# A change to a kernel

A Trainium2 kernel in raw Bass. Each change is traced through the code before it is run; then its result is given, and at the end why.

## The inputs

From the reference program:

~~~python
kernel_name = 'mk_conv_seq_d2_conv_nchw384_r4_2826e3'
~~~

The reference program's inputs, by name, type and shape:

~~~text
x: float32 [16, 96, 56, 56]
L0_conv_dw_w: float32 [96, 1, 7, 7]
L0_conv_dw_b: float32 [96]
L0_conv_ln_w: float32 [96]
L0_conv_ln_b: float32 [96]
L0_conv_w1: float32 [96, 384]
L0_conv_b1: float32 [384]
L0_conv_grn_gamma: float32 [384]
L0_conv_grn_beta: float32 [384]
L0_conv_w2: float32 [384, 96]
L0_conv_b2: float32 [96]
L1_conv_weight: float32 [96, 1, 3, 3]
L1_conv_bias: float32 [96]
~~~

## The kernel

This version passes the check below.

~~~python
from contextlib import ExitStack
import numpy as np
import concourse.bass as bass
from concourse import mybir
ALU = mybir.AluOpType
ACT = mybir.ActivationFunctionType
AX = mybir.AxisListType
F32 = mybir.dt.float32
F32R = mybir.dt.float32r
BF16 = mybir.dt.bfloat16
I32 = mybir.dt.int32
U32 = mybir.dt.uint32
NIMG, C, H, W = 16, 96, 56, 56
HID = 4 * C
HW = H * W
PAIR = 2 * W
NPAIR = H // 2
JP = NPAIR + 1
CB = 4
RUN = 4 * W
NRUN = H // 4
CR = CB * NRUN
CM = 2 * CR
NI2 = NIMG // 2
IG = 4
G = NIMG // IG
NBATCH = C // CB
NBODY = NBATCH // 2
HALO = 2
SLOTS = NPAIR + 2 * HALO
NPIX = NIMG * NPAIR
NCOL = NIMG * JP
LSTEP = 64
TW = 2 * LSTEP
LPAD = LSTEP
CH = 448
NCH = HW // CH
MT = HID // 128
FIX = 65536.0
AHEAD = ((0, 1), (2,), (3,), ())
LN_EPS = 1e-6
GRN_EPS = 1e-6
SQ_SPLIT = 4
SQ_WIDE = SQ_SPLIT * CH
Z_USES = ((NCH + 1) // 2, NCH // 2)
LEAD = 2
BLEAD = 1
def need(eng, sem, value):
    if isinstance(value, int) and value <= 0:
        return
    eng.wait_ge(sem, value)
def forwards(v, n):
    (part, (bank, _), (step, _)) = v.ap
    return bass.AP(tensor=v.tensor, offset=v.offset + LSTEP - 1,
                   ap=[part, [LSTEP, n], [bank, 2], [-1, W]])
def z_slot(p, t):
    return 2 * p + t % 2
def build(nc, x, dw_w, dw_b, ln_w, ln_b, w1, b1, grn_gamma, grn_beta, w2, b2, cw, cb, out):
    y_dram = nc.dram_tensor("y_scratch", (NIMG, C, H, W), F32)
    z_dram = nc.dram_tensor("z_scratch", (NIMG, C, H, W), F32)
    st_dram = nc.dram_tensor("stats_scratch", (2, NIMG, HW), F32)
    KA, KC = 4, 2
    lines_a = nc.dram_tensor("lines_a", (LPAD + C * TW * KA + TW + LPAD,), F32)
    lines_c = nc.dram_tensor("lines_c", (LPAD + C * TW * KC + TW + LPAD,), F32)
    with ExitStack() as ctx:
        def sb(name, shape, dt=F32):
            return ctx.enter_context(nc.sbuf_tensor(name, shape, dt))
        def sem(name):
            return ctx.enter_context(nc.semaphore(name))
        ident = sb("ident", [128, 128])
        ones = sb("ones", [128, 128])
        pick = sb("pick", [2, C], F32R)
        halves = sb("halves", [128, MT])
        bias_a = sb("bias_a", [TW, C])
        bias_c = sb("bias_c", [TW, C])
        rk = sb("rk", [TW, C])
        ck = sb("ck", [TW, C])
        w1h = sb("w1h", [C, HID], F32R)
        w1l = sb("w1l", [C, HID], F32R)
        b1t = sb("b1t", [128, MT])
        b1g = sb("b1g", [128, MT])
        w2r = sb("w2r", [128, MT, C])
        w2s = sb("w2s", [128, 2, MT, C])
        gam = sb("gam", [128, MT])
        bet = sb("bet", [128, MT])
        lnw = sb("lnw", [C, 1])
        lnb = sb("lnb", [C, 1])
        b2c = sb("b2c", [C, 1])
        cvec = sb("cvec", [C, 1])
        ss = sb("ss", [128, 2, MT, 2])
        ss3 = sb("ss3", [128, MT])
        gx = sb("gx", [128, MT])
        gsum = sb("gsum", [128, 1])
        gden = sb("gden", [128, 1])
        grec = sb("grec", [128, 1])
        gnx = sb("gnx", [128, MT])
        gsc = sb("gsc", [128, MT])
        ARENA, ARENA_R = 28672, 18816
        arena = sb("arena", [128, ARENA])
        arena_r = sb("arena_r", [128, ARENA_R], F32R)
        class Carve:
            def __init__(self, region, limit):
                self.region, self.limit, self.at = region, limit, 0
            def __call__(self, parts, *dims):
                size = int(np.prod(dims))
                v = self.region[0:parts, self.at:self.at + size]
                self.at += size
                assert self.at <= self.limit, self.at
                if len(dims) > 1:
                    names = "abcdef"[:len(dims)]
                    v = v.rearrange(f"p ({' '.join(names)}) -> p {' '.join(names)}",
                                    **{n: d for n, d in zip(names[1:], dims[1:])})
                return v
        conv, conv_r = Carve(arena, ARENA), Carve(arena_r, ARENA_R)
        xin = conv(CM, 2, NI2, RUN)
        toep = conv(PAIR, 2, CB, KA * TW)
        toep_h = conv_r(PAIR, 2, CB, KA * TW)
        toep_l = conv_r(PAIR, 2, CB, KA * TW)
        xt_h = conv_r(PAIR, 2, CB, SLOTS, NIMG)
        xt_l = conv_r(PAIR, 2, CB, SLOTS, NIMG)
        yt = conv(TW, 2, NI2, 2, 2, CB * NRUN)
        ost = conv(CM, 2, NI2, RUN)
        mean = conv(TW, NPIX)
        m2 = conv(TW, NPIX)
        dev = conv(TW, NPIX)
        dsq = conv(TW, 2, NPIX)
        rstd = conv(TW, NPIX)
        var = conv(TW, NPIX)
        root = conv(TW, NPIX)
        rstd_in = conv(TW, NPIX)
        res1 = conv(IG * NPAIR, G * PAIR)
        wa = conv(C, 49)
        wc = conv(C, 9)
        wc1 = conv(C, 9)
        wc2 = conv(C, 9)
        wc3 = conv(C, 9)
        la = conv(C, KA * TW)
        lc = conv(C, KC * TW)
        w1r = conv(C, HID)
        w1g = conv(C, HID)
        zrow = conv(1, TW + LPAD)
        bq = [conv(TW, C) for _ in range(3)]
        stb = conv_r(IG * NPAIR, 2, G * PAIR)
        mlp, mlp_r = Carve(arena, ARENA), Carve(arena_r, ARENA_R)
        yraw = mlp_r(C, 2, HW).bitcast(F32)
        rows = mlp_r(2, 2, HW)
        yh = mlp_r(C, HW)
        yl = mlp_r(C, HW)
        ct = mlp(C, 2, CH)
        xr = mlp(C, HW)
        hid = mlp(128, 2, MT, HW)
        vt = mlp(C, 2, CH)
        rt = mlp(C, 2, CH).bitcast(I32)
        dt = mlp(C, 2, CH)
        zt = mlp(C, 4, CH)
        sqd = mlp(128, SQ_WIDE // 2).bitcast(BF16)
        BANK = 512
        psum = ctx.enter_context(nc.psum_tensor("psum", [128, 8, BANK], F32))
        bank = [psum[:, i, :] for i in range(8)]
        p_in, p_conv = bank[0:2], bank[2:4]
        p_back = [psum[:, 4:6, :], psum[:, 6:8, :]]
        p_stat = psum[:, 0:2, :]
        p_h, p_rstd, p_o = bank[0:3], bank[3:5], bank[6:8]
        p_grn = [b[:, CH:CH + MT] for b in p_o]
        small_in = sem("small_in")
        dw_in = sem("dw_in")
        consts = sem("consts")
        prep = sem("prep")
        dve_chain = sem("dve_chain")
        halo = sem("halo")
        lines_made = sem("lines_made")
        lines_out = sem("lines_out")
        w1_made = sem("w1_made")
        b1_mm = sem("b1_mm")
        b1_made = sem("b1_made")
        stages = {k: {n: sem(f"{k}_{n}") for n in ("x0", "x1", "t0", "t1", "st0", "st1", "th", "tl", "tin", "xh", "xt",
                                                   "conv", "yt", "back", "out")} for k in "ac"}
        wel = sem("wel")
        m2_done = sem("m2_done")
        var_ready = sem("var_ready")
        root_ready = sem("root_ready")
        stat_in = sem("stat_in")
        stat_t = sem("stat_t")
        stat_split = sem("stat_split")
        stat_out = sem("stat_out")
        y_in = [sem("y_in0"), sem("y_in1")]
        x_in = [sem(f"x_in{t}") for t in range(NCH)]
        r_in = [sem("r_in0"), sem("r_in1")]
        bc_done = sem("bc_done")
        scale_done = sem("scale_done")
        yh_ready = sem("yh_ready")
        yn_ready = sem("yn_ready")
        xc_ready = sem("xc_ready")
        h_done = sem("h_done")
        gelu_done = sem("gelu_done")
        sq_act = sem("sq_act")
        ss_ready = sem("ss_ready")
        gx_ready = sem("gx_ready")
        gsum_done = sem("gsum_done")
        grn_step = sem("grn_step")
        w2_ready = sem("w2_ready")
        o_done = sem("o_done")
        v_ready = sem("v_ready")
        r_ready = sem("r_ready")
        d_ready = sem("d_ready")
        z_ready = sem("z_ready")
        z_out = [sem(f"z_out{i}") for i in range(4)]
        def tile_group(v, p, s, h):
            return v[:, p, :, HALO + h:HALO + NPAIR:2, IG * s:IG * s + IG].rearrange("p c m i -> p i c m")
        def bank_group(s, h):
            return p_in[s % 2][0:PAIR, IG * CR * h:IG * CR * (h + 1)].rearrange("p (i c m) -> p i c m", i=IG, c=CB)
        def rows_group(p, s):
            i = IG // 2 * s
            return ost[:, p, i:i + IG // 2, :].rearrange("p i (n r w) -> p (i n) r w", r=2, w=W)
        def bodies(eng, body, peeled=1):
            for it in range(peeled):
                body(it, it == 0, False)
            with eng.Fori(peeled, NBODY - 1) as it:
                body(it, False, False)
            body(NBODY - 1, False, True)
        def steps(eng, step):
            step(0, 0)
            step(1, 1)
            step(2, 0)
            with eng.Fori(1, (NIMG - 2) // 2) as q:
                step(2 * q + 1, 1)
                step(2 * q + 2, 0)
            step(NIMG - 1, 1)
            step(NIMG, 0)
        x_v = x.rearrange("b c h w -> b c (h w)")
        y_v = y_dram.ap().rearrange("b c h w -> b c (h w)")
        z_v = z_dram.ap().rearrange("b c h w -> b c (h w)")
        out_v = out.rearrange("b c h w -> b c (h w)")
        NSMALL = 11
        block = ctx.enter_context(nc.Block())
        @block.sync
        def _(sp):
            def load_rows(S, src, b, s):
                rows_of = src.rearrange("(i g) c (m t) -> g (c m) i t", g=2, t=RUN)
                for g in range(2):
                    sp.dma_start(xin[CR * g:CR * g + CR, s, :, :], rows_of[g][bass.ds(b * CR, CR)]).then_inc(S[f"x{s}"], 16)
            sp.dma_start(wa, dw_w.rearrange("c o h w -> c (o h w)")).then_inc(dw_in, 16)
            load_rows(stages["a"], x_v, 0, 0)
            for dst, src in ((wc, cw.rearrange("c o h w -> c (o h w)")),
                             (bias_a[:, :], dw_b.rearrange("(o c) -> o c", o=1).to_broadcast([TW, C])),
                             (bq[0], cb.rearrange("(o c) -> o c", o=1).to_broadcast([TW, C])),
                             (w1r, w1),
                             (b1t[:, :], b1.rearrange("(t p) -> p t", p=128)),
                             (w2r[:, :, :], w2.rearrange("(t p) c -> p t c", p=128)),
                             (gam[:, :], grn_gamma.rearrange("(t p) -> p t", p=128)),
                             (bet[:, :], grn_beta.rearrange("(t p) -> p t", p=128)),
                             (lnw[:, :], ln_w.rearrange("(p o) -> p o", o=1)),
                             (lnb[:, :], ln_b.rearrange("(p o) -> p o", o=1)),
                             (b2c[:, :], b2.rearrange("(p o) -> p o", o=1))):
                sp.dma_start(dst, src, allow_slow_non_contiguous=True).then_inc(small_in, 16)
            def store_lines(lines, made, kt):
                end = LPAD + C * TW * kt
                sp.dma_start(lines.ap()[LPAD:end].rearrange("(c n) -> c n", c=C), made).then_inc(lines_out, 16)
                sp.dma_start(lines.ap()[0:LPAD].rearrange("(o n) -> o n", o=1), zrow[:, 0:LPAD]).then_inc(lines_out, 16)
                sp.dma_start(lines.ap()[end:end + TW + LPAD].rearrange("(o n) -> o n", o=1), zrow).then_inc(lines_out, 16)
            sp.wait_ge(lines_made, 1)
            store_lines(lines_a, la, KA)
            sp.wait_ge(lines_out, 3 * 16)
            def load_tables(S, lines, kt, buf, b, s):
                for r in range(2):
                    shifted = bass.AP(tensor=lines, offset=b * (CB * kt * TW) + LPAD + r * LSTEP - (LSTEP - 1),
                                      ap=[[1, W], [kt * TW, CB], [1, kt * TW]])
                    sp.dma_start(buf[W * r:W * r + W, s, :, 0:kt * TW], shifted).then_inc(S[f"t{s}"], 16)
            def tables_a(b, s):
                need(sp, stages["a"]["tl"], CB * (b - 1))
                load_tables(stages["a"], lines_a, KA, toep, b, s)
            def tables_c(b, s):
                need(sp, stages["c"]["conv"], CB * (b - 1))
                load_tables(stages["c"], lines_c, KC, toep_h.bitcast(F32), b, s)
            def conv_transfers(S, src, dst, tables, ahead):
                runs_of = dst.rearrange("(i g) c (m t) -> g (c m) i t", g=2, t=RUN)
                def store(b, s):
                    sp.wait_ge(S["out"], G * b + G)
                    for g in range(2):
                        sp.dma_start(runs_of[g][bass.ds(b * CR, CR)], ost[CR * g:CR * g + CR, s, :, :]).then_inc(S[f"st{s}"], 16)
                def body(it, first, last):
                    for s in range(2):
                        b = 2 * it + s
                        if not (last and s == 1):
                            need(sp, S["tin"], G * b)
                            load_rows(S, src, b + 1, 1 - s)
                            if ahead:
                                tables(b + 1, 1 - s)
                        if not ahead:
                            tables(b, s)
                        if not (isinstance(b, int) and b < 3):
                            store(b - 3, 1 - s)
                bodies(sp, body, 2)
                for b in range(NBATCH - 3, NBATCH):
                    store(b, b % 2)
            tables_a(0, 0)
            conv_transfers(stages["a"], x_v, y_v, tables_a, True)
            sp.wait_ge(lines_made, 2)
            store_lines(lines_c, lc, KC)
            for s in range(2):
                sp.wait_ge(stages["a"][f"st{s}"], 32 * NBODY)
            sp.wait_ge(lines_out, 6 * 16)
            def load_y(i, p):
                need(sp, scale_done, NCH * (i - 1))
                sp.dma_start(yraw[:, p, :], y_v[i]).then_inc(y_in[p], 16)
            def load_stats(i, p):
                need(sp, bc_done, NCH * (i - 1))
                sp.dma_start(rows[:, p, :].bitcast(F32), st_dram.ap().rearrange("q i t -> i q t")[i]).then_inc(r_in[p], 16)
            def load_x(i, t):
                need(sp, v_ready, NCH * (i - 1) + t + 1)
                sp.dma_start(xr[:, CH * t:CH * t + CH], x_v[i][:, CH * t:CH * t + CH]).then_inc(x_in[t], 16)
            def store_z(i, p, t):
                sp.wait_ge(z_ready, NCH * i + t + 1)
                sp.dma_start(z_v[i][:, CH * t:CH * t + CH], zt[:, z_slot(p, t), :]).then_inc(z_out[z_slot(p, t)], 16)
            def step(i, p, more_y=True, more_x=True):
                if more_y:
                    load_y(i + 2, p)
                    load_stats(i + 2, p)
                for t in range(NCH):
                    store_z(i - 1, 1 - p, t)
                    if more_x:
                        load_x(i, t)
            load_y(0, 0)
            load_y(1, 1)
            sp.wait_ge(wel, 3 * C)
            for t in range(NCH):
                load_x(0, t)
            sp.wait_ge(stat_split, 1)
            sp.dma_start(st_dram.ap().rearrange("q (g i) (m t) -> (i m) (q g) t", i=IG, t=PAIR),
                         stb.rearrange("p q (g t) -> p (q g) t", g=G).bitcast(F32)).then_inc(stat_out, 16)
            sp.wait_ge(stat_out, 16)
            load_stats(0, 0)
            load_stats(1, 1)
            load_y(2, 0)
            load_stats(2, 0)
            step(1, 1)
            step(2, 0)
            with sp.Fori(1, (NIMG - 4) // 2) as q:
                step(2 * q + 1, 1)
                step(2 * q + 2, 0)
            step(NIMG - 3, 1)
            step(NIMG - 2, 0, more_y=False)
            step(NIMG - 1, 1, more_y=False)
            step(NIMG, 0, more_y=False, more_x=False)
            for k in range(4):
                sp.wait_ge(z_out[k], 16 * Z_USES[k % 2] * NIMG // 2)
            load_rows(stages["c"], z_v, 0, 0)
            sp.wait_ge(halo, 2)
            conv_transfers(stages["c"], z_v, out_v, tables_c, False)
            for s in range(2):
                sp.wait_ge(stages["c"][f"st{s}"], 32 * NBODY)
        @block.gpsimd
        def _(pool):
            pool.memset(ident[:, :], 0.0).then_inc(prep, 1)
            pool.iota(rk[:, :].bitcast(I32), pattern=[[1, C]], base=1, channel_multiplier=0).then_inc(prep, 1)
            pool.memset(ones[:, :], 1.0).then_inc(consts, 1)
            pool.memset(pick[:, :].bitcast(F32), 1.0).then_inc(consts, 1)
            pool.memset(halves[:, :], 0.5).then_inc(consts, 1)
            pool.wait_ge(prep, 2)
            pool.affine_select(out=ident[:, :], in_=ident[:, :], compare_op=ALU.not_equal, fill=1.0,
                               base=0, pattern=[[-1, 128]], channel_multiplier=1).then_inc(consts, 1)
            A = stages["a"]
            pool.wait_ge(halo, 1)
            def table_low(b, s, p):
                pool.wait_ge(A["th"], CB * b + s + 1)
                need(pool, A["conv"], CB * (b - 2) + s + 1)
                pool.tensor_tensor(toep_l[:, p, s, :], toep[:, p, s, :], toep_h[:, p, s, :].bitcast(F32), ALU.subtract).then_inc(A["tl"], 1)
            for s in range(CB):
                table_low(0, s, 0)
            def add(it, first, last):
                for k in range(2 * CB):
                    p, s = divmod(k, CB)
                    b = 2 * it + p
                    n = CB * b + s
                    if not (last and p == 1):
                        for q in AHEAD[s]:
                            table_low(b + 1, q, 1 - p)
                    pool.wait_ge(wel, 3 * n + 3)
                    need(pool, m2_done, n)
                    pool.tensor_tensor(m2, m2, dsq[:, k % 2, :], ALU.add).then_inc(m2_done, 1)
            bodies(pool, add)
            pool.wait_ge(stages["a"]["conv"], C)
            def low(i, p, t):
                n = NCH * i + t
                pool.wait_ge(yh_ready, n + 1)
                need(pool, h_done, MT * (n + 1 - NCH))
                pool.tensor_tensor(yl[:, CH * t:CH * t + CH], ct[:, (t + p) % 2, :], yh[:, CH * t:CH * t + CH].bitcast(F32),
                                   ALU.subtract).then_inc(yn_ready, 1)
            def step(i, p):
                fixed = isinstance(i, int)
                for t in range(NCH):
                    if t == NCH - 1 and not (fixed and i == NIMG):
                        pool.wait_ge(ss_ready, i + 1)
                        pool.tensor_tensor(gx[:, :], ss3[:, :], halves[:, :], ALU.pow).then_inc(gx_ready, 1)
                    if not (fixed and i >= NIMG - 1):
                        low(i + 1, 1 - p, t)
            for t in range(NCH):
                low(0, 0, t)
            steps(pool, step)
        @block.tensor
        def _(pe):
            pe.wait_ge(consts, 4)
            def bias_products():
                pe.wait_ge(small_in, 16 * NSMALL)
                pe.wait_ge(w1_made, 1)
                for t in range(MT):
                    nc.tensor.matmul(bank[6][:, t:t + 1], w1r[:, 128 * t:128 * t + 128], lnb[:, :], start=True, stop=True)
                nc.tensor.matmul(bank[6][0:C, LSTEP:LSTEP + HID], ones[0:C, 0:C], w1g, start=True, stop=True)
                for t in range(MT):
                    mm = nc.tensor.matmul(bank[7][0:C, 0:1], w2r[:, t, :], bet[:, t:t + 1], start=(t == 0), stop=(t == MT - 1))
                mm.then_inc(b1_mm, 1)
            def conv_stage(S, kt, slot0, parts, between=None):
                def tin(b, s, p):
                    n = G * b + s
                    if s == 0:
                        pe.wait_ge(S[f"x{p}"], 16 * (b - p) + 32)
                    need(pe, S["xt"], n - 1)
                    for h in range(2):
                        for i in range(IG // 2):
                            at = CM * (IG // 2 * h + i)
                            mm = nc.tensor.transpose(p_in[s % 2][0:PAIR, at:at + CM],
                                                     xin[:, p, IG // 2 * s + i, PAIR * h:PAIR * h + PAIR], ident[0:CM, 0:CM])
                    mm.then_inc(S["tin"], 1)
                def convolve(b, s, p, then_back):
                    n = CB * b + s
                    if s == 0:
                        if S is stages["a"]:
                            pe.wait_ge(S["tl"], CB * b + CB)
                        else:
                            pe.wait_ge(S[f"t{p}"], 16 * (b - p) + 32)
                        pe.wait_ge(S["xt"], G * b + G)
                    need(pe, S["yt"], n - 1)
                    todo = [(k, w, v) for k in range(kt) for w, v in parts]
                    for n, (k, w, v) in enumerate(todo):
                        if then_back and n == len(todo) - 1:
                            back_waits(b - 1, s)
                        mm = nc.tensor.matmul(p_conv[s % 2][:, 0:NCOL], w[:, p, s, TW * k:TW * k + TW],
                                              v[:, p, s, slot0 + k:slot0 + k + JP, :].rearrange("p j i -> p (j i)"),
                                              start=(n == 0), stop=(n == len(todo) - 1))
                    mm.then_inc(S["conv"], 1)
                def back_waits(b, s):
                    if s == 0:
                        pe.wait_ge(S["yt"], CB * b + CB)
                    need(pe, S["out"], G * b + s - 1)
                    if between and isinstance(b, int) and (b, s) == (0, 1):
                        pe.wait_ge(b1_made, 2)
                def back(b, s, p):
                    for n in range(IG):
                        i, h = divmod(n, 2)
                        i += IG // 2 * s
                        for r in range(2):
                            q = LSTEP * (1 - r)
                            mm = nc.tensor.transpose(p_back[s % 2][0:CM, 1 - r, LSTEP * n:LSTEP * n + LSTEP],
                                                     yt[q:q + LSTEP, p, i, (h + 1 - r) % 2].rearrange("p g m -> p (g m)"),
                                                     ident[q:q + LSTEP, q:q + LSTEP])
                    mm.then_inc(S["back"], 1)
                for s in range(G):
                    tin(0, s, 0)
                def body(it, first, last):
                    for p in range(2):
                        b = 2 * it + p
                        if between and first and p == 1:
                            between()
                        for s in range(G):
                            if not (last and p == 1):
                                for q in AHEAD[s]:
                                    tin(b + 1, q, 1 - p)
                            convolve(b, s, p, not (first and p == 0))
                            if not (first and p == 0):
                                back(b - 1, s, 1 - p)
                bodies(pe, body)
                for s in range(G):
                    back_waits(NBATCH - 1, s)
                    back(NBATCH - 1, s, 1)
            conv_stage(stages["a"], KA, 0, ((toep_h, xt_h), (toep_h, xt_l), (toep_l, xt_h)), bias_products)
            pe.wait_ge(stages["a"]["out"], C)
            pe.wait_ge(stat_in, 1)
            for g in range(G):
                for r in range(2):
                    a = LSTEP * (1 - r)
                    mm = nc.tensor.transpose(p_stat[0:IG * NPAIR, 1 - r, LSTEP * g:LSTEP * g + LSTEP],
                                             rstd_in[a:a + LSTEP, IG * NPAIR * g:IG * NPAIR * (g + 1)], ident[a:a + LSTEP, a:a + LSTEP])
            mm.then_inc(stat_t, 1)
            pe.wait_ge(stat_split, 1)
            def bcast(i, p, t):
                if t == 0:
                    pe.wait_ge(r_in[p], 8 * (i - p) + 16)
                need(pe, scale_done, NCH * i + t - 1)
                nc.tensor.matmul(p_rstd[(t + p) % 2][0:C, 0:CH], pick[:, :], rows[:, p, CH * t:CH * t + CH], start=True, stop=True).then_inc(bc_done, 1)
            def up(i, p, t):
                pe.wait_ge(yn_ready, NCH * i + t + 1)
                for m in range(MT):
                    need(pe, gelu_done, MT * (NCH * i + t) + m + 1 - MT)
                    w, cols = slice(128 * m, 128 * m + 128), slice(CH * t, CH * t + CH)
                    nc.tensor.matmul(p_h[m][:, 0:CH], w1h[:, w], yh[:, cols], start=True, stop=False)
                    nc.tensor.matmul(p_h[m][:, 0:CH], w1h[:, w], yl[:, cols], start=False, stop=False)
                    nc.tensor.matmul(p_h[m][:, 0:CH], w1l[:, w], yh[:, cols], start=False, stop=True).then_inc(h_done, 1)
            def down(i, p, t):
                if t == 0:
                    pe.wait_ge(w2_ready, i + 1)
                need(pe, v_ready, NCH * i + t - 1)
                k = (t + p) % 2
                for m in range(MT):
                    mm = nc.tensor.matmul(p_o[k][0:C, 0:CH], w2s[:, p, m, :], hid[:, p, m, CH * t:CH * t + CH],
                                          start=(m == 0), stop=(m == MT - 1))
                mm.then_inc(o_done, 1)
            def step(i, p):
                fixed = isinstance(i, int)
                head, tail = fixed and i == 0, fixed and i == NIMG
                ahead = not (fixed and i >= NIMG - 1)
                for t in range(NCH + LEAD):
                    if head and t < NCH - 1:
                        bcast(0, 0, t + 1)
                    if t < NCH and not tail:
                        up(i, p, t)
                    if t == 0 and not head:
                        pe.wait_ge(gx_ready, i)
                        need(pe, v_ready, NCH * (i - 1) - 1)
                        nc.tensor.matmul(p_grn[1 - p], ones[:, :], gx[:, :], start=True, stop=True).then_inc(gsum_done, 1)
                    if t >= LEAD and not head:
                        down(i - 1, 1 - p, t - LEAD)
                    if 0 <= t - BLEAD < NCH and ahead and not head:
                        bcast(i + 1, 1 - p, t - BLEAD)
                if head:
                    for t in range(NCH):
                        bcast(1, 1, t)
            bcast(0, 0, 0)
            steps(pe, step)
            pe.wait_ge(v_ready, NCH * NIMG)
            conv_stage(stages["c"], KC, 1, ((toep_h, xt_h), (toep_h, xt_l)))
        @block.scalar
        def _(act):
            act.wait_ge(small_in, 16 * NSMALL)
            act.wait_ge(halo, 1)
            def conv_stage(S, bias, scale, rows_too):
                def xt_copy(b, s, p):
                    act.wait_ge(S["tin"], G * b + s + 1)
                    if s == 0:
                        need(act, S["conv"], CB * (b - 1))
                    for h in range(2):
                        ins = nc.scalar.activation(tile_group(xt_h, p, s, h), bank_group(s, h), ACT.Identity)
                    ins.then_inc(S["xh"], 1)
                def yt_copy(b, s, p):
                    n = CB * b + s
                    act.wait_ge(S["conv"], n + 1)
                    if s == 0:
                        need(act, S["back"], G * (b - 1))
                    if S is stages["a"]:
                        need(act, wel, 3 * (n - 2 * CB) + 1)
                    cols = p_conv[s % 2][:, 0:NCOL].rearrange("p (j i g) -> p i g j", i=NI2, g=2)
                    to = yt[:, p].rearrange("p i q g (c m) -> p q i g c m", c=CB)[:, :, :, :, s, :]
                    for part, q, shift in ((slice(0, TW), 1, 0), (slice(0, LSTEP), 0, 0), (slice(LSTEP, TW), 0, 1)):
                        j = q + 2 * shift
                        ins = nc.scalar.activation(to[part, q], cols[part, :, :, j:j + 2 * NRUN - 1:2], ACT.Identity,
                                                   bias=bias[part, bass.ds(n, 1)], scale=scale)
                    ins.then_inc(S["yt"], 1)
                def out_copy(b, s, p):
                    act.wait_ge(S["back"], G * b + s + 1)
                    if s == 0:
                        need(act, S[f"st{p}"], 16 * (b - p))
                    nc.scalar.activation(rows_group(p, s), forwards(p_back[s % 2][0:CM], IG), ACT.Identity).then_inc(S["out"], 1)
                def table_high(b, s, p):
                    if s == 0:
                        act.wait_ge(S[f"t{p}"], 16 * (b - p) + 32)
                    need(act, S["conv"], CB * (b - 2) + s + 1)
                    nc.scalar.activation(toep_h[:, p, s, :], toep[:, p, s, :], ACT.Identity).then_inc(S["th"], 1)
                for s in range(G):
                    xt_copy(0, s, 0)
                if rows_too:
                    for s in range(CB):
                        table_high(0, s, 0)
                def body(it, first, last):
                    for p in range(2):
                        b = 2 * it + p
                        for s in range(G):
                            if not (last and p == 1):
                                for q in AHEAD[s]:
                                    xt_copy(b + 1, q, 1 - p)
                                    if rows_too:
                                        table_high(b + 1, q, 1 - p)
                            yt_copy(b, s, p)
                            if rows_too and not (first and p == 0):
                                out_copy(b - 1, s, 1 - p)
                bodies(act, body)
                if rows_too:
                    for s in range(G):
                        out_copy(NBATCH - 1, s, 1)
            conv_stage(stages["a"], bias_a, 1.0, True)
            def squares(i, p, m, part):
                t0, t1 = ((0, SQ_SPLIT), (SQ_SPLIT, NCH))[part]
                act.wait_ge(gelu_done, MT * (NCH * i + t1 - 1) + m + 1)
                need(act, sq_act, 2 * MT * i + MT * part + m)
                nc.scalar.activation(sqd[:, 0:CH * (t1 - t0)], hid[:, p, m, CH * t0:CH * t1], ACT.Square,
                                     accum_out=ss[:, p, m, part:part + 1]).then_inc(sq_act, 1)
            def with_constant(i, t):
                cols = slice(CH * t, CH * t + CH)
                act.wait_ge(x_in[t], 16 * i + 16)
                nc.scalar.activation(xr[:, cols], xr[:, cols], ACT.Identity, bias=cvec[:, 0:1], scale=FIX).then_inc(xc_ready, 1)
            act.wait_ge(var_ready, 1)
            nc.scalar.activation(root, var, ACT.Sqrt).then_inc(root_ready, 1)
            def step(i, p):
                fixed = isinstance(i, int)
                tail = fixed and i == NIMG
                need(act, o_done, NCH * (i - 1))
                for t in range(NCH):
                    if not (fixed and i == 0):
                        with_constant(i - 1, t)
                    if tail:
                        continue
                    for m in range(MT):
                        n = MT * (NCH * i + t) + m
                        act.wait_ge(h_done, n + 1)
                        nc.scalar.activation(hid[:, p, m, CH * t:CH * t + CH], p_h[m][:, 0:CH], ACT.Gelu, bias=b1g[:, m:m + 1]).then_inc(gelu_done, 1)
                    if SQ_SPLIT <= t:
                        squares(i, p, t - SQ_SPLIT, 0)
                if not tail:
                    for m in range(MT):
                        squares(i, p, m, 1)
            steps(act, step)
            act.wait_ge(halo, 2)
            conv_stage(stages["c"], bias_c, -1.0 / FIX, False)
        @block.vector
        def _(dve):
            chain = [0]
            def link(ins):
                chain[0] += 1
                ins.then_inc(dve_chain, 1)
                dve.wait_ge(dve_chain, chain[0])
            def clear_halos():
                for v in (xt_h, xt_l):
                    for slots in (slice(0, HALO), slice(HALO + NPAIR, SLOTS)):
                        ins = dve.memset(v[:, :, :, slots, :].bitcast(F32), 0.0)
                return ins
            link(clear_halos())
            dve.memset(mean, 0.0)
            dve.memset(m2, 0.0)
            dve.memset(la, 0.0)
            dve.memset(zrow, 0.0)
            link(dve.memset(lc, 0.0))
            dve.sem_inc(halo, 1)
            dve.wait_ge(prep, 2)
            link(dve.tensor_copy(ck[:, :], rk[:, :].bitcast(I32)))
            link(dve.reciprocal(rk[:, :], ck[:, :]))
            link(dve.tensor_scalar(ck[:, :], rk[:, :], -1.0, 1.0, ALU.mult, ALU.add))
            dve.wait_ge(dw_in, 16)
            for dy in range(7):
                for dx in range(7):
                    at = (dy + 1) * LSTEP + dx - 3
                    ins = dve.tensor_copy(la[:, at:at + 1], wa[:, 7 * dy + dx:7 * dy + dx + 1])
            link(ins)
            dve.sem_inc(lines_made, 1)
            def setup():
                dve.wait_ge(small_in, 16 * NSMALL)
                link(dve.tensor_scalar(wc1.bitcast(U32), wc.bitcast(U32), 0x7FFFFFFF, None, ALU.bitwise_and))
                link(dve.tensor_scalar(wc1, wc1, 2.0 ** -14, 1.0, ALU.max, ALU.min))
                link(dve.tensor_scalar(wc2.bitcast(U32), wc.bitcast(U32), 0x80000000, None, ALU.bitwise_and))
                link(dve.tensor_tensor(wc1.bitcast(U32), wc1.bitcast(U32), wc2.bitcast(U32), ALU.bitwise_or))
                link(dve.tensor_scalar(wc2, wc, 0.0, None, ALU.not_equal))
                link(dve.tensor_tensor(wc1, wc1, wc2, ALU.mult))
                link(dve.tensor_tensor(wc1, wc1, wc, ALU.subtract))
                link(dve.tensor_tensor(wc1, wc1, wc, ALU.add))
                link(dve.tensor_scalar(wc2, wc1, float(np.sqrt(2.0)), None, ALU.mult))
                link(dve.tensor_scalar(wc3.bitcast(U32), wc2.bitcast(U32), 0xFF800000, None, ALU.bitwise_and))
                link(dve.tensor_tensor(wc3, wc3, wc1, ALU.subtract))
                link(dve.tensor_tensor(wc3, wc3, wc1, ALU.add))
                for dy in range(3):
                    for dx in range(3):
                        at = (dy + 1) * LSTEP + dx - 1
                        ins = dve.tensor_copy(lc[:, at:at + 1], wc3[:, 3 * dy + dx:3 * dy + dx + 1])
                link(ins)
                dve.sem_inc(lines_made, 1)
                link(dve.tensor_scalar(bq[1], bq[0], FIX, FIX * 32767.0, ALU.mult, ALU.min))
                link(dve.tensor_scalar(bq[1], bq[1], -FIX * 32768.0, None, ALU.max))
                link(dve.tensor_copy(bq[2].bitcast(I32), bq[1]))
                link(dve.tensor_tensor(bq[1], bq[1], bq[2].bitcast(I32), ALU.subtract))
                link(dve.scalar_tensor_tensor(out=bq[1], in0=bq[1], scalar=0.0, in1=bq[2].bitcast(I32), op0=ALU.is_lt, op1=ALU.subtract))
                link(dve.scalar_tensor_tensor(out=bq[1], in0=bq[1], scalar=-1.0 / FIX, in1=bq[0], op0=ALU.mult, op1=ALU.subtract))
                link(dve.tensor_tensor(bias_c[:, :], bq[1], bq[0], ALU.add))
                dve.tensor_scalar(w1g, w1r, lnw[:, 0:1], None, ALU.mult).then_inc(w1_made, 1)
            def finish_setup():
                dve.wait_ge(b1_mm, 1)
                dve.tensor_tensor(b1g[:, :], bank[6][:, 0:MT], b1t[:, :], ALU.add)
                link(dve.scalar_tensor_tensor(out=w1g, in0=bank[6][0:C, LSTEP:LSTEP + HID], scalar=-1.0 / C, in1=w1g, op0=ALU.mult, op1=ALU.add))
                link(dve.tensor_copy(w1h[:, :], w1g))
                dve.tensor_tensor(w1l[:, :], w1g, w1h[:, :].bitcast(F32), ALU.subtract).then_inc(b1_made, 1)
                link(dve.tensor_tensor(cvec[:, :], bank[7][0:C, 0:1], b2c[:, :], ALU.add))
                dve.tensor_scalar(cvec[:, :], cvec[:, :], FIX, None, ALU.mult).then_inc(b1_made, 1)
            A = stages["a"]
            def runs(v):
                return v.rearrange("p (a m) -> p a m", m=NRUN)
            def low_part(S, b, s, p):
                n = G * b + s
                dve.wait_ge(S["xh"], n + 1)
                for h in range(2):
                    ins = dve.tensor_tensor(tile_group(xt_l, p, s, h), bank_group(s, h), tile_group(xt_h, p, s, h).bitcast(F32), ALU.subtract)
                ins.then_inc(S["xt"], 1)
            def conv_stage(S, update, first_thing=None, between=None):
                for s in range(G):
                    low_part(S, 0, s, 0)
                if first_thing:
                    first_thing()
                def body(it, first, last):
                    for p in range(2):
                        b = 2 * it + p
                        if between and first and p == 1:
                            between()
                        for s in range(G):
                            if not (last and p == 1):
                                for q in AHEAD[s]:
                                    low_part(S, b + 1, q, 1 - p)
                            update(b, s, p)
                bodies(dve, body)
            def update(b, s, p):
                n = CB * b + s
                dve.wait_ge(A["yt"], n + 1)
                need(dve, wel, 3 * n)
                dve.tensor_tensor(runs(dev), yt[:, p].rearrange("p i q g (c m) -> p (i q g) c m", c=CB)[:, :, s], runs(mean), ALU.subtract).then_inc(wel, 1)
                dve.wait_ge(wel, 3 * n + 1)
                dve.scalar_tensor_tensor(out=mean, in0=dev, scalar=rk[:, bass.ds(n, 1)], in1=mean, op0=ALU.mult, op1=ALU.add).then_inc(wel, 1)
                need(dve, m2_done, n - 1)
                dve.scalar_tensor_tensor(out=dsq[:, s % 2, :], in0=dev, scalar=ck[:, bass.ds(n, 1)], in1=dev, op0=ALU.mult, op1=ALU.mult).then_inc(wel, 1)
            conv_stage(A, update, setup, finish_setup)
            dve.wait_ge(wel, 3 * C)
            dve.wait_ge(m2_done, C)
            dve.tensor_scalar(var, m2, 1.0 / C, LN_EPS, ALU.mult, ALU.add).then_inc(var_ready, 1)
            def in_order(to, v):
                to = to.rearrange("p (i g m h) -> p h i g m", i=NI2, g=2, h=2)
                v = v.rearrange("p (i q g m) -> p q i g m", i=NI2, q=2, g=2)
                for second in range(2):
                    part = slice(LSTEP * second, LSTEP * second + LSTEP)
                    for h in range(2):
                        ins = dve.tensor_copy(to[part, h], v[part, (h + second) % 2])
                return ins
            dve.wait_ge(root_ready, 1)
            link(dve.reciprocal(rstd, root))
            link(dve.tensor_tensor(dsq[:, 0, :], rstd, rstd, ALU.mult))
            link(dve.tensor_tensor(dsq[:, 0, :], dsq[:, 0, :], var, ALU.mult))
            link(dve.tensor_scalar(dsq[:, 0, :], dsq[:, 0, :], -0.5, 1.5, ALU.mult, ALU.add))
            link(dve.tensor_tensor(rstd, rstd, dsq[:, 0, :], ALU.mult))
            in_order(rstd_in, rstd).then_inc(stat_in, 1)
            dve.wait_ge(stat_t, 1)
            link(dve.tensor_copy(res1.rearrange("p (g h w) -> p g h w", g=G, h=2), forwards(p_stat[0:IG * NPAIR], G)))
            link(dve.tensor_copy(stb[:, 0, :], res1))
            dve.tensor_tensor(stb[:, 1, :], res1, stb[:, 0, :].bitcast(F32), ALU.subtract).then_inc(stat_split, 1)
            def scale(i, p, t):
                dve.wait_ge(bc_done, NCH * i + t + 1)
                if t == 0:
                    dve.wait_ge(y_in[p], 8 * (i - p) + 16)
                need(dve, yn_ready, NCH * i + t - 1)
                k = (t + p) % 2
                dve.tensor_tensor(ct[:, k, :], yraw[:, p, CH * t:CH * t + CH], p_rstd[k][0:C, 0:CH], ALU.mult).then_inc(scale_done, 1)
            def high(i, p, t):
                dve.wait_ge(scale_done, NCH * i + t + 1)
                need(dve, h_done, MT * (NCH * (i - 1) + t + 1))
                dve.tensor_copy(yh[:, CH * t:CH * t + CH], ct[:, (t + p) % 2, :]).then_inc(yh_ready, 1)
            def normalise(i, p, t):
                for stage in (scale, high):
                    stage(i, p, t)
            def grn_sums(i, p):
                dve.wait_ge(sq_act, 2 * MT * (i + 1))
                dve.tensor_reduce(ss3[:, :], ss[:, p, :, :], AX.X, ALU.add).then_inc(ss_ready, 1)
            def grn_scale(i, p):
                n = 5 * i
                dve.wait_ge(gsum_done, i + 1)
                dve.tensor_reduce(gsum[:, :], p_grn[p], AX.X, ALU.add).then_inc(grn_step, 1)
                dve.wait_ge(grn_step, n + 1)
                dve.tensor_scalar(gden[:, :], gsum[:, :], 1.0 / HID, GRN_EPS, ALU.mult, ALU.add).then_inc(grn_step, 1)
                dve.wait_ge(grn_step, n + 2)
                dve.reciprocal(grec[:, :], gden[:, :]).then_inc(grn_step, 1)
                dve.wait_ge(grn_step, n + 3)
                dve.scalar_tensor_tensor(out=gnx[:, :], in0=gx[:, :], scalar=grec[:, 0:1], in1=gam[:, :], op0=ALU.mult, op1=ALU.mult).then_inc(grn_step, 1)
                dve.wait_ge(grn_step, n + 4)
                dve.tensor_scalar(gsc[:, :], gnx[:, :], FIX, FIX, ALU.mult, ALU.add).then_inc(grn_step, 1)
                dve.wait_ge(grn_step, n + 5)
                for m in range(MT):
                    ins = dve.tensor_scalar(w2s[:, p, m, :], w2r[:, m, :], gsc[:, m:m + 1], None, ALU.mult)
                ins.then_inc(w2_ready, 1)
            def residual(i, p, t):
                n = NCH * i + t
                dve.wait_ge(o_done, n + 1)
                dve.wait_ge(xc_ready, n + 1)
                dve.tensor_tensor(vt[:, (t + p) % 2, :], xr[:, CH * t:CH * t + CH], p_o[(t + p) % 2][0:C, 0:CH], ALU.add).then_inc(v_ready, 1)
            def nearest(i, p, t):
                k = (t + p) % 2
                dve.wait_ge(v_ready, NCH * i + t + 1)
                dve.tensor_scalar(rt[:, k, :], vt[:, k, :], -FIX * 32768.0, FIX * 32767.0, ALU.max, ALU.min).then_inc(r_ready, 1)
            def above(i, p, t):
                k = (t + p) % 2
                dve.wait_ge(r_ready, NCH * i + t + 1)
                dve.tensor_tensor(dt[:, k, :], vt[:, k, :], rt[:, k, :], ALU.subtract).then_inc(d_ready, 1)
            def floor_of(i, p, t):
                k = (t + p) % 2
                dve.wait_ge(d_ready, NCH * i + t + 1)
                need(dve, z_out[z_slot(p, t)], 8 * Z_USES[t % 2] * (i - p) + 16 * (t // 2))
                dve.scalar_tensor_tensor(out=zt[:, z_slot(p, t), :], in0=dt[:, k, :], scalar=0.0, in1=rt[:, k, :],
                                         op0=ALU.is_lt, op1=ALU.subtract).then_inc(z_ready, 1)
            def step(i, p):
                fixed = isinstance(i, int)
                head, tail = fixed and i == 0, fixed and i == NIMG
                ahead = not (fixed and i >= NIMG - 1)
                if head:
                    for t in range(1, NCH):
                        normalise(0, 0, t)
                    for t in range(NCH):
                        if t == NCH - 1:
                            grn_sums(i, p)
                        normalise(1, 1, t)
                    return
                grn_scale(i - 1, 1 - p)
                if not (fixed and i == 1):
                    for stage in (residual, nearest, above, floor_of):
                        stage(i - 2, p, NCH - 1)
                for t in range(NCH):
                    if t == NCH - 1 and not tail:
                        grn_sums(i, p)
                    for norm, rnd in ((scale, residual), (high, nearest), (None, above), (None, floor_of)):
                        if norm and ahead:
                            norm(i + 1, 1 - p, t)
                        if t > 0:
                            rnd(i - 1, 1 - p, t - 1)
                if tail:
                    for stage in (residual, nearest, above, floor_of):
                        stage(i - 1, 1 - p, NCH - 1)
            normalise(0, 0, 0)
            steps(dve, step)
            dve.wait_ge(z_ready, NCH * NIMG)
            dve.wait_ge(sq_act, 2 * MT * NIMG)
            link(clear_halos())
            dve.sem_inc(halo, 1)
            S = stages["c"]
            def out_copy(b, s, p):
                dve.wait_ge(S["back"], G * b + s + 1)
                if s == 0:
                    need(dve, S[f"st{p}"], 16 * (b - p))
                dve.tensor_copy(rows_group(p, s), forwards(p_back[s % 2][0:CM], IG)).then_inc(S["out"], 1)
            def last_batch(b, s, p):
                if not (isinstance(b, int) and b == 0):
                    out_copy(b - 1, s, 1 - p)
            conv_stage(S, last_batch)
            for s in range(G):
                out_copy(NBATCH - 1, s, 1)
_INS = ["x", "L0_conv_dw_w", "L0_conv_dw_b", "L0_conv_ln_w", "L0_conv_ln_b", "L0_conv_w1", "L0_conv_b1",
        "L0_conv_grn_gamma", "L0_conv_grn_beta", "L0_conv_w2", "L0_conv_b2", "L1_conv_weight", "L1_conv_bias"]
def kernel(**inputs):
    import numpy as _np
    import concourse.bacc as _bacc
    from concourse import mybir as _mybir
    from concourse.bass_utils import run_bass_kernel_spmd as _run
    nc = _bacc.Bacc("TRN2", target_bir_lowering=False, num_devices=1)
    arrays, args = {}, []
    for name in _INS:
        a = _np.ascontiguousarray(inputs[name])
        arrays[f"in_{name}_dram"] = a
        args.append(nc.dram_tensor(f"in_{name}_dram", a.shape, _mybir.dt.from_np(a.dtype), kind="ExternalInput").ap())
    args.append(nc.dram_tensor("out_0_dram", (NIMG, C, H, W), F32, kind="ExternalOutput").ap())
    build(nc, *args)
    r = _run(nc, [arrays], core_ids=[0])
    return r.results[0]["out_0_dram"]
~~~

## The check

Each version is built for the chip and then run in the instruction-level simulator with its race detector on. The run must end, and the outputs must be finite and agree with the reference within bounds. A version can fail by a data race, a semaphore race, a deadlock, NaN or inf, wrong values, a read of memory that it has not written, or a refusal by the build. The simulator fills memory that was never written with NaN and refuses most reads of bytes that still belong to an earlier tile.

## Change 1, to the kernel above

~~~diff
--- before.py
+++ after.py
@@ -69,7 +69,7 @@
             return ctx.enter_context(nc.semaphore(name))
         ident = sb("ident", [128, 128])
         ones = sb("ones", [128, 128])
-        pick = sb("pick", [2, C], F32R)
+        pick = sb("pick", [C + 2, C], F32R)
         halves = sb("halves", [128, MT])
         bias_a = sb("bias_a", [TW, C])
         bias_c = sb("bias_c", [TW, C])
@@ -142,8 +142,8 @@
         bq = [conv(TW, C) for _ in range(3)]
         stb = conv_r(IG * NPAIR, 2, G * PAIR)
         mlp, mlp_r = Carve(arena, ARENA), Carve(arena_r, ARENA_R)
-        yraw = mlp_r(C, 2, HW).bitcast(F32)
-        rows = mlp_r(2, 2, HW)
+        ywide = mlp_r(C + 2, 2, HW)
+        yraw, rows = ywide[0:C].bitcast(F32), ywide[C:C + 2].bitcast(F32)
         yh = mlp_r(C, HW)
         yl = mlp_r(C, HW)
         ct = mlp(C, 2, CH)
@@ -304,8 +304,8 @@
                 need(sp, scale_done, NCH * (i - 1))
                 sp.dma_start(yraw[:, p, :], y_v[i]).then_inc(y_in[p], 16)
             def load_stats(i, p):
-                need(sp, bc_done, NCH * (i - 1))
-                sp.dma_start(rows[:, p, :].bitcast(F32), st_dram.ap().rearrange("q i t -> i q t")[i]).then_inc(r_in[p], 16)
+                need(sp, scale_done, NCH * (i - 1))
+                sp.dma_start(rows[:, p, :], st_dram.ap().rearrange("q i t -> i q t")[i]).then_inc(r_in[p], 16)
             def load_x(i, t):
                 need(sp, v_ready, NCH * (i - 1) + t + 1)
                 sp.dma_start(xr[:, CH * t:CH * t + CH], x_v[i][:, CH * t:CH * t + CH]).then_inc(x_in[t], 16)
@@ -325,12 +325,6 @@
             sp.wait_ge(wel, 3 * C)
             for t in range(NCH):
                 load_x(0, t)
-            sp.wait_ge(stat_split, 1)
-            sp.dma_start(st_dram.ap().rearrange("q (g i) (m t) -> (i m) (q g) t", i=IG, t=PAIR),
-                         stb.rearrange("p q (g t) -> p (q g) t", g=G).bitcast(F32)).then_inc(stat_out, 16)
-            sp.wait_ge(stat_out, 16)
-            load_stats(0, 0)
-            load_stats(1, 1)
             load_y(2, 0)
             load_stats(2, 0)
             step(1, 1)
@@ -354,9 +348,10 @@
             pool.memset(ident[:, :], 0.0).then_inc(prep, 1)
             pool.iota(rk[:, :].bitcast(I32), pattern=[[1, C]], base=1, channel_multiplier=0).then_inc(prep, 1)
             pool.memset(ones[:, :], 1.0).then_inc(consts, 1)
-            pool.memset(pick[:, :].bitcast(F32), 1.0).then_inc(consts, 1)
-            pool.memset(halves[:, :], 0.5).then_inc(consts, 1)
-            pool.wait_ge(prep, 2)
+            pool.memset(pick[:, :].bitcast(F32), 0.0).then_inc(prep, 1)
+            pool.memset(halves[:, :], 0.5).then_inc(prep, 1)
+            pool.wait_ge(prep, 4)
+            pool.memset(pick[C:C + 2, :].bitcast(F32), 1.0).then_inc(consts, 1)
             pool.affine_select(out=ident[:, :], in_=ident[:, :], compare_op=ALU.not_equal, fill=1.0,
                                base=0, pattern=[[-1, 128]], channel_multiplier=1).then_inc(consts, 1)
             A = stages["a"]
@@ -399,7 +394,7 @@
             steps(pool, step)
         @block.tensor
         def _(pe):
-            pe.wait_ge(consts, 4)
+            pe.wait_ge(consts, 3)
             def bias_products():
                 pe.wait_ge(small_in, 16 * NSMALL)
                 pe.wait_ge(w1_made, 1)
@@ -485,8 +480,9 @@
             def bcast(i, p, t):
                 if t == 0:
                     pe.wait_ge(r_in[p], 8 * (i - p) + 16)
+                    pe.wait_ge(y_in[p], 8 * (i - p) + 16)
                 need(pe, scale_done, NCH * i + t - 1)
-                nc.tensor.matmul(p_rstd[(t + p) % 2][0:C, 0:CH], pick[:, :], rows[:, p, CH * t:CH * t + CH], start=True, stop=True).then_inc(bc_done, 1)
+                nc.tensor.matmul(p_rstd[(t + p) % 2][0:C, 0:CH], pick[:, :], ywide[:, p, CH * t:CH * t + CH], start=True, stop=True).then_inc(bc_done, 1)
             def up(i, p, t):
                 pe.wait_ge(yn_ready, NCH * i + t + 1)
                 for m in range(MT):
@@ -598,6 +594,12 @@
                 nc.scalar.activation(xr[:, cols], xr[:, cols], ACT.Identity, bias=cvec[:, 0:1], scale=FIX).then_inc(xc_ready, 1)
             act.wait_ge(var_ready, 1)
             nc.scalar.activation(root, var, ACT.Sqrt).then_inc(root_ready, 1)
+            act.wait_ge(stat_split, 1)
+            act.dma_start(st_dram.ap().rearrange("q (g i) (m t) -> (i m) (q g) t", i=IG, t=PAIR),
+                          stb.rearrange("p q (g t) -> p (q g) t", g=G).bitcast(F32)).then_inc(stat_out, 16)
+            act.wait_ge(stat_out, 16)
+            for p in range(2):
+                act.dma_start(rows[:, p, :], st_dram.ap().rearrange("q i t -> i q t")[p]).then_inc(r_in[p], 16)
             def step(i, p):
                 fixed = isinstance(i, int)
                 tail = fixed and i == NIMG
~~~

### Trace

1. The diff, hunk by hunk.
- `pick` grows from [2, 96] to [98, 96], F32R.
- `yraw` and `rows` become partitions 0:96 and 96:98 of one carve `ywide` [98, 2, 3136] in `arena_r`. `yh` and `yl` move down by 6272 elements.
- `load_stats` waits on `scale_done` in place of `bc_done`.
- SP loses `wait_ge(stat_split, 1)`, the store to `st_dram`, `wait_ge(stat_out, 16)` and the first two `load_stats`.
- GpSimd: `pick` is zeroed, then partitions 96:98 are set to 1.0. `prep` counts to 4, and `consts` counts to 3.
- PE waits `consts >= 3`.
- `bcast` also waits on `y_in[p]` and streams all 98 partitions of `ywide`.
- ScalarE takes over the stats store and the first two stats loads.

2. New layout of `arena_r`, in elements per partition.
- MLP view before: `yraw` 0:6272, `rows` 6272:12544, `yh` 12544:15680, `yl` 15680:18816.
- MLP view after: `ywide` 0:6272, `yh` 6272:9408, `yl` 9408:12544. The total shrinks.
- Conv view: `toep_h` is 2·4·512 = 4096, at 0:4096. `toep_l` is at 4096:8192. `xt_h` is 2·4·32·16 = 4096, at 8192:12288. `xt_l` is at 12288:16384. `stb` is 2·448 = 896, at 16384:17280.
- Does anything in the new MLP view overlap `stb`? The view ends at 12544, so `stb` stays intact while ScalarE's DMA reads it.

3. Do the writes to `rows` meet conv readers?
- `rows` now lies on partitions 96:98, columns 0:6272, over `toep_h` and `toep_l` (112 partitions).
- Those are read by the stage a matmuls and by `table_low`.
- ScalarE issues the first loads after `act.wait_ge(stat_split, 1)`. The `stat_split` increment follows `dve.wait_ge(stat_t, 1)`, which follows PE's `pe.wait_ge(stages["a"]["out"], C)`.
- Each `out` count follows `back`, `yt` and `conv`. `conv` at 96 follows `pe.wait_ge(S["tl"], CB * b + CB)` for b = 23. The chain closes.

4. Do the moved `yh` and `yl` meet conv users?
- `yh` now covers the end of `toep_l` and the start of `xt_h`. `yl` covers the rest of `xt_h` and the start of `xt_l`.
- The first `yh` write is `high(0, 0, 0)`, after `scale_done >= 1`, which follows `bc_done` and so `stat_split`.
- The first `yl` write waits `yh_ready >= 1`. Both come after all of stage a.
- For stage c, `clear_halos` follows `z_ready >= 112`, which follows every `down` and so every `up` and `low`.
- The tables for stage c load after `sp.wait_ge(halo, 2)`. No overlap is left open.

5. GpSimd constants.
- `prep` gets four increments: `ident`, `rk`, `pick`, `halves`. `pool.wait_ge(prep, 4)` precedes the second `pick` memset, `affine_select` and the later `pow` that reads `halves`.
- `consts` gets three increments: `ones`, `pick[96:98]`, `ident`. This matches `pe.wait_ge(consts, 3)`.
- The second memset starts at partition 96, a quadrant start.
- VectorE still has `dve.wait_ge(prep, 2)` before it reads `rk`. Can other increments now make the 2? The first two increments in program order are still `ident` and the iota.
- The Trainium skill ("GPSIMD Engine Reference") states that an instruction completes only when all eight cores are done, and that each core starts the next instruction after finishing its own share. The completion of the third instruction therefore implies each core has finished the iota's share. This is not a certain fault.

6. The new matmul.
- `pick` [98, 96] and `ywide[:, p, cols]` [98, 448] both start at partition 0 and are both F32R. The output is [96, 448] in one bank.
- Rows 0:96 of `pick` are zero, so finite `y` adds nothing.
- All 98 partitions must be written before the read. `y_in[p] >= 8·(i−p)+16` and `r_in[p]` at the same value cover this: 16 for i = 0, 16 for i = 1, 32 for i = 2, and 128 for i = 15 with p = 1.
- The loads written to `r_in[1]` are images 1, 3, …, 15, eight in all, which gives 128. The counts agree.

7. Overwriting `ywide[:, p]` while PE reads it.
- `load_y(2, 0)` waits `scale_done >= 7`.
- The seventh `scale` waits `bc_done >= 7`, so all seven `bcast(0, 0, t)` have completed.
- For i = 8 the wait is 49, which covers image 6. For i = 15 it is 98, which covers image 13.
- The same wait in `load_stats` is stronger than the old `bc_done` wait.

8. The waits removed from SP, taken one at a time.
- `stat_out >= 16` ordered the `st_dram` store before SP's reads. Now `load_stats(2, 0)` waits `scale_done >= 7`. That follows `bc_done`, then `r_in[0] >= 16`, then ScalarE's load, which is issued after `act.wait_ge(stat_out, 16)`. This closes by chain.
- Can `r_in[0] >= 16` be met by SP's load? That load is issued only after the wait has passed, so it cannot.
- `stat_split >= 1` also stood after the `load_x(0, t)` loop, not before it, so those loads keep only `wel >= 288` as before.
- `load_y(2, 0)` carries its own wait.
- In `step(1, 1)`, `load_y(3, 1)` waits `scale_done >= 14`, after `y_in[1]` and `r_in[1]` have reached 16.

9. Deadlock through the new ScalarE block.
- ScalarE waits `stat_split` after the Sqrt that raises `root_ready`.
- VectorE needs `root_ready`, raises `stat_in`, and waits `stat_t`.
- PE needs `out >= 96`, which ScalarE has already issued in `conv_stage`. No cycle forms.
- `bcast(0, 0, 0)` needs `y_in[0]`. `load_y(0, 0)` follows `st0`, `st1 >= 384` and `lines_out >= 96`, all independent of the MLP.
- In PE `step(1, 1)`, `bcast(2, 0, 0)` needs `load_y(2, 0)` and `load_stats(2, 0)`, both released at `scale_done = 7`, which is reached in VectorE's head step.
- SP's later order is unchanged, and `load_stats(i + 2, p)` now has the same wait as the `load_y` just ahead of it.

10. DMA legality on ScalarE.
- The Trainium skill ("DMA: Bandwidth & Descriptors") states that ACT issues hardware-generated DMAs like SP, and that a cast needs GpSimd.
- `rows` is bitcast to F32 at its definition, and `stb` is bitcast at the call. The `st_dram` tensor is F32, so no cast arises.
- `[p]` on "i q t" gives [2, 3136], which matches `rows[:, p, :]`.
- `stat_out` is unused before this DMA. Each `r_in[p]` has one transfer in flight at a time, although two engines now increment it.

11. Weighing.
- No step found a fault that is certain on any schedule.
- The remaining exposure is `dve.wait_ge(prep, 2)`, now with four increments and no ordering between the third and fourth increments and that wait. It rests on GpSimd completing in order.
- `dw_in`, `consts` and `halo` behave as before.
- The riskiest new access is PE's read of `ywide[0:96]` against SP's reload. It is closed by `pe.wait_ge(y_in[p], 8 * (i - p) + 16)` on the read side and by `need(sp, scale_done, NCH * (i - 1))` on the write side.
- The forecast is a pass, with a semaphore race on `prep` or a build refusal of the mixed-dtype view as the lesser risks.

Verdict before the run: it passes the check (chance of passing: 80 in 100).

### Result

The version failed with a data race.

~~~text
RaceCondition: Serialization hazard (Pool instruction with Q7 core 0 writing SBUF partitions 96-111 then Pool instruction with Q7 core 6 writing SBUF partitions 96-111): the earlier instruction is Pool instruction #11 and engine Pool is only synchronized with Pool instructions through #10 when the current instruction issues; two Q7 cores both reading, or both writing, the same 16 SBUF partitions at the same time can corrupt data and hang the Pool engine (seen on trn2 hardware). Make the Pool engine wait for the earlier instruction's completion before it issues the current one.
Earlier instruction:
I-806 :  PL Memset wait:S[prep]>=4 out=[dt.float32@pick_set+9216:[[96, 2], [1, 96]]] mode=Const constant=1065353216  update:S[consts]++1
Current instruction:
I-807 :  PL TensorScalarAffineSelect out=[dt.float32@ident_set:[[128, 128], [1, 128]]] in=[R[Pool_val_1065353216_808], dt.float32@ident_set:[[128, 128], [1, 128]]] base=0 pattern=[[-1, 128]] channel_multiplier=1 compare_op=AluOpType.not_equal fill_value=nan  update:S[consts]++1
~~~

## Trying a fix

The message pairs Pool instruction #11, the memset of `pick[C:C + 2, :]`, with the `affine_select` on `ident`. Pool cores are counted from an operand's start partition. The memset starts at 96, so core 0 writes partitions 96-111's slice; `affine_select` starts at 0, so core 6 serves the same slice. `pool.wait_ge(prep, 4)` stands before both and covers Pool only through #10. Nothing orders the pair; the tensors differ, but the hazard concerns the partitions. The new partition-96 memset set it off. A repair can make Pool wait for that memset before `affine_select` issues. Its increment is the second on `consts`, after `ones`, so `pool.wait_ge(consts, 2)` between them suffices and changes no count. Every other printed Pool compute operand starts at partition 0.

~~~diff
--- before.py
+++ after.py
@@ -353,4 +353,5 @@
             pool.wait_ge(prep, 4)
             pool.memset(pick[C:C + 2, :].bitcast(F32), 1.0).then_inc(consts, 1)
+            pool.wait_ge(consts, 2)
             pool.affine_select(out=ident[:, :], in_=ident[:, :], compare_op=ALU.not_equal, fill=1.0,
                                base=0, pattern=[[-1, 128]], channel_multiplier=1).then_inc(consts, 1)
~~~

`consts` reaches 2 only from `ones` and the small memset, since the third increment is issued after the new wait; PE still sees 3. No cycle can form, because neither counted instruction waits on another engine. Earlier Pool work is already covered by `prep` at 4. The remaining risk is a fault the early stop hid: the extra `prep` increments beside VectorE's wait for 2, or the stats transfers on ScalarE and the shared `ywide`. Their chains appear closed, so a pass is likely. Chance of passing: 86 in 100.

The patched version passed the check.

The pass confirms that the wait on the small memset was all that the check still required, and that the new increments on `prep` and the moved stats transfers are accepted together; no hunk was tested alone, and the patched version was not run on a chip. The patch cures the fault. It gives up only the overlap of the small memset with `affine_select`, and no part of the change. The printed code shows no other place to mend.

## Why change 1 failed

The rule comes from the message: where different Q7 cores serve the same 16 SBUF partitions in two Pool instructions, both reading or both writing them, a completion wait is needed between the two. Here both write, and they do so on different tensors. Before the change each Pool compute operand started at partition 0, so each group of 16 partitions always belonged to one core, and Pool instructions in a row needed no such wait. The message reports corruption and hangs seen on trn2.

The trace in hindsight. Step 5 went wrong. It passed the new memset with "The second memset starts at partition 96, a quadrant start.", which checks legality only. It also noted that `pool.wait_ge(prep, 4)` precedes both the second `pick` memset and `affine_select`, but never asked what orders those two against each other. Yet the same step cited the Trainium skill's statement that each core starts the next instruction after finishing its own share, so consecutive Pool instructions do not hold the cores together.

Step 11 ranked `dve.wait_ge(prep, 2)` as the remaining exposure. The patched version keeps that line and the four `prep` increments, and the check accepts them: the later two come after the two that the wait counts. Step 11 was wrong that `consts` behaves as before: its count fell from 4 to 3, and its last two increments are on the two instructions of the race. Step 11 also named PE's read of `ywide` as the riskiest access; the patch leaves that read untouched. The layout and semaphore counts in steps 2, 6 and 7 recount correctly.

To carry over. When a change gives a GpSimd compute instruction an operand whose start partition differs from those of the GpSimd instructions around it, count the cores from each operand's start partition. Where two instructions put different cores on the same 16 SBUF partitions, both reading or both writing, check that GpSimd waits for the earlier one's completion before it issues the later one, even when they use different tensors.
